# A change to a kernel

A Trainium2 kernel in raw Bass. Each change is traced through the code before it is run; then its result is given, and at the end why.

## The inputs

From the reference program:

~~~python
kernel_name = 'mk_seq_postln_d2_jaxref_r8_50f977'
~~~

The reference program's inputs, by name, type and shape:

~~~text
L0_attn_x: float32 [8, 512, 128]
L0_attn_Wq: float32 [128, 128]
L0_attn_Wm: float32 [128, 128]
L0_attn_W1: float32 [128, 256]
L0_attn_W2: float32 [256, 128]
L0_attn_g1: float32 [128]
L0_attn_b1: float32 [128]
L0_attn_g2: float32 [128]
L0_attn_b2: float32 [128]
L0_ffn_router_w: float32 [64, 128]
L0_ffn_w_gate: float32 [64, 128, 96]
L0_ffn_w_up: float32 [64, 128, 96]
L0_ffn_w_down: float32 [64, 96, 128]
L0_ffn_ws_gate_up: float32 [128, 192]
L0_ffn_ws_down: float32 [96, 128]
L1_attn_ln_w: float32 [128]
L1_attn_ln_b: float32 [128]
L1_attn_Wh: float32 [128, 512]
L1_attn_bh: float32 [512]
L1_attn_Wqk: float32 [128, 128]
L1_attn_bqk: float32 [128]
L1_attn_qk_w: float32 [4, 128]
L1_attn_qk_b: float32 [4, 128]
L1_attn_rel_table: float32 [32]
L1_attn_Wout: float32 [256, 128]
L1_attn_bout: float32 [128]
L1_ffn_Wg: float32 [8, 128]
L1_ffn_W1: float32 [8, 512, 128]
L1_ffn_b1: float32 [8, 512]
L1_ffn_Wo: float32 [128, 256]
L1_ffn_bo: float32 [128]
~~~

## The kernel

This version passes the check below. Parts that the changes do not touch are left out, as marked.

~~~python
import numpy as np
import concourse.bass as bass
from concourse import mybir
from contextlib import ExitStack
F32 = mybir.dt.float32
F32R = mybir.dt.float32r
I32 = mybir.dt.int32
U32 = mybir.dt.uint32
ALU = mybir.AluOpType
ACT = mybir.ActivationFunctionType
AX = mybir.AxisListType
P = 128
B, L, D = 8, 512, 128
T = B * L
NT = L // P
PAIRS = B // 2
# ... lines 17 to 23 left out
NKEY = T * K0N
NEG = -3.0e38
G, HID, QK = 32, 256, 128
BIAS_SCALE = float(QK) ** 0.5
NBUCKET, MAXDIST = 32, 128
# ... lines 29 to 34 stand in the diff
    return ap.unsqueeze(len(shape) - 1).broadcast_to(shape)
def bcast_mid(ap, n):
    return ap.unsqueeze(1).broadcast_to([ap.shape[0], n, ap.shape[1]])
def bucket_runs():
    exact = NBUCKET // 2
    runs = []
    for n in range(G):
# ... lines 42 to 45 left out
                            * np.float32(NBUCKET - exact))
            b = min(b, NBUCKET - 1)
        if runs and runs[-1][2] == b:
            runs[-1] = (runs[-1][0], runs[-1][1] + 1, b)
        else:
            runs.append((n, 1, b))
    return runs
class StageC:
    def __init__(self, nc, sb, sem, region):
        self.nc = nc
        keep = {}
        def k(name, shape, dt=F32):
            keep[name] = sb("c_" + name, shape, dt)
# ... lines 59 to 63 left out
        k("wout", [P, 2, D]); k("wo", [P, H1]); k("woT", [P, 2, D])
# ... lines 65 to 78 left out
    def buffers(self, sb):
# ... lines 80 to 101 left out
        self.contrib_loaded, self.out_stored = self.sem("contrib_loaded"), [self.sem(f"out_stored{u}") for u in range(2)]
        self.w1_loaded = [self.sem(f"w1_loaded{q}") for q in range(2)]
        self.s = {n: self.sem("c_" + n) for n in """w1_mm w1_hi w1_lo sum_step y st_r mv_r rz_step r12 z zT_mm zh zl
            v_mm gate_mm qk_mm sig5 prod5 quads diag_mm t1 t2 atd off_mm off2 av_mm go w_mm y3 st_a mv_a rs_step rf_step rs_a x3
            x3T_mm x3h x3l lg_mm gate_step sig_d combT_mm combT cb_mm b_mm a_mm sig g gc acc out_mm y4 st_f mv_f rs_f outb""".split()}
    def setup_sync(self, sp):
# ... lines 108 to 119 left out
        for dst, src in loads:
            sp.dma_start(dst, src).then_inc(self.setup_loaded, 16)
# ... lines 122 to 159 left out
        chain(g.tensor_copy(k["sel"][:, :, :], k["sel_f"][:, :, :]))
        g.tensor_copy(k["bout_hi"][:, :], k["bout"][:, :, :].rearrange("o j d -> o (j d)"))
        chain(g.tensor_copy(k["bo_hi"][:, :], k["bo16"][:, :]))
        g.tensor_tensor(k["bout_lo"][:, :], k["bout"][:, :, :].rearrange("o j d -> o (j d)"), k["bout_hi"][:, :].bitcast(F32), ALU.subtract)
        chain(g.tensor_tensor(k["bo_lo"][:, :], k["bo16"][:, :], k["bo_hi"][:, :].bitcast(F32), ALU.subtract))
# ... lines 165 to 186 left out
        t, k, bank = self.nc.tensor, self.k, self.bank
# ... lines 188 to 200 left out
    def setup_act(self, act):
        a, k, bank = self.nc.scalar, self.k, self.bank
        act.wait_ge(self.setup_cols, 1)
        a.copy(k["cols"][:, :], bank[3][:, 0:NROWS])
        a.copy(k["woT"][:, :, :], bank[3][:, 128:128 + 2 * D].rearrange("p (h d) -> p h d", h=2)).then_inc(self.act_setup, 1)
        act.wait_ge(self.setup_cols, 2)
        a.copy(k["vb"][:, :], bank[7][0:1, 0:HID])
        a.copy(k["bcols"][:, :], bank[3][:, 0:3]).then_inc(self.act_setup, 1)
    @staticmethod
# ... lines 210 to 221 stand in the diff
        self.load_contrib(sp, 0)
        for q in range(4):
            if q >= 2:
# ... lines 225 to 247 stand in the diff
        src = self.contrib_view[r] if isinstance(r, int) else self.contrib_view[bass.ds(r, 1)].rearrange("o p j d -> (o p) j d")
        sp.dma_start(self.b["c"][:, :, :], src).then_inc(self.contrib_loaded, 16)
    def store_out(self, sp, f, u):
        dst = self.out_view[f] if isinstance(f, int) else self.out_view[bass.ds(f, 1)].rearrange("o p j d -> (o p) j d")
        sp.dma_start(dst, self.b[f"outb{u}"][:, :].rearrange("p (j d) -> p j d", d=D)).then_inc(self.out_stored[u], 16)
    def pool(self, pool):
        g, b, s, k = self.nc.gpsimd, self.b, self.s, self.k
        def rstd(name, n, step, at, done):
            var = b["mv_" + name][:, :].rearrange("p (j t) -> p j t", t=2)[:, :, 1]
            pool.wait_ge(s["mv_" + name], n)
            g.tensor_tensor(b["rs_" + name][:, :], var, k["eps"][:, :], ALU.add).then_inc(s[step], 1)
            pool.wait_ge(s[step], at)
            g.tensor_tensor(b["rs_" + name][:, :], b["rs_" + name][:, :], k["mhalf"][:, :], ALU.pow).then_inc(s[done], 1)
        def add_expert(f, e):
            pool.wait_ge(s["gc"], 8 * f + (e + 1))
# ... lines 263 to 277 stand in the diff
                pool.wait_ge(s["sum_step"], 3 * r + 2)
                if not (isinstance(r, int) and r == 0):
# ... lines 280 to 285 stand in the diff
            if f is not None:
                add_expert(f, 3)
                add_expert(f, 4)
            if r is not None:
                n = r + 1
                rstd("r", n, "rz_step", 6 * r + 1, "rz_step")
                var = b["mv_r"][:, :].rearrange("p (j t) -> p j t", t=2)[:, :, 1]
                pool.wait_ge(s["rz_step"], 6 * r + 2)
                g.tensor_tensor(b["rq"][:, :], b["rs_r"][:, :], b["rs_r"][:, :], ALU.mult).then_inc(s["rz_step"], 1)
                pool.wait_ge(s["rz_step"], 6 * r + 3)
                g.tensor_tensor(b["rq"][:, :], b["rq"][:, :], var, ALU.mult).then_inc(s["rz_step"], 1)
                pool.wait_ge(s["rz_step"], 6 * r + 4)
                g.tensor_tensor(b["rq"][:, :], b["rq"][:, :], k["eps"][:, :], ALU.add).then_inc(s["rz_step"], 1)
                pool.wait_ge(s["rz_step"], 6 * r + 5)
                g.tensor_tensor(b["rq"][:, :], b["rq"][:, :], k["mhalf"][:, :], ALU.pow).then_inc(s["rz_step"], 1)
                pool.wait_ge(s["rz_step"], 6 * r + 6)
                g.tensor_tensor(b["rz"][:, :], b["rq"][:, :], b["rs_r"][:, :], ALU.mult).then_inc(s["r12"], 1)
            if f is not None:
                add_expert(f, 5)
            if a is not None:
                rstd("a", a + 1, "rs_step", a + 1, "rs_a")
# ... lines 307 to 313 stand in the diff
        cols, SIG = k["cols"], ACT.Sigmoid
        X, Y, Z = bank[5], bank[6], bank[7]
        for q in range(8):
            act.wait_ge(s["w1_mm"], q + 1)
            a_.copy(b["w1_hi"][:, q, :], bank[q % 4][:, :]).then_inc(s["w1_hi"], 1)
        def gate(a, step, src, bias=None):
            if step >= 2:
                act.wait_ge(s["prod5"], 5 * a + (step - 1))
            kw = {} if bias is None else {"bias": bias}
            a_.activation(b[f"sgt{step % 2}"][:, :], src[:, :], SIG, **kw).then_inc(s["sig5"], 1)
        def sig(f, kk):
            e, h = divmod(kk, 2)
            act.wait_ge(s["b_mm"], 16 * f + (kk + 1))
            if kk >= 2:
# ... lines 328 to 370 stand in the diff
        cols = k["cols"]
        X, Y, Z = bank[5], bank[6], bank[7]
        for q in range(8):
            dve.wait_ge(s["w1_hi"], q + 1)
            v.tensor_tensor(b["w1_lo"][:, q, :], bank[q % 4][:, :], b["w1_hi"][:, q, :].bitcast(F32), ALU.subtract).then_inc(s["w1_lo"], 1)
        v.memset(self.landing(), 0.0).then_inc(s["y4"], 1)
        for u in range(2):
            v.memset(self.landing(), 0.0).then_inc(self.out_stored[u], 16)
        dve.wait_ge(self.setup_pool, self.pool_done)
        def stats(name, src, n):
            st = b["st_" + name][:, :].rearrange("p (j t) -> p j t", t=6)
            mv = b["mv_" + name][:, :].rearrange("p (j t) -> p j t", t=2)
            for j in range(NT):
                ins = v.bn_stats(st[:, j, :], src[:, j * D:(j + 1) * D])
            ins.then_inc(s["st_" + name], 1)
            dve.wait_ge(s["st_" + name], n)
            v.memset(self.landing(), 0.0)
            for j in range(NT):
                ins = v.bn_aggr(mv[:, j, :], st[:, j, :])
            ins.then_inc(s["mv_" + name], 1)
        def norm(name, dst, src, rs, done):
            mv = b["mv_" + name][:, :].rearrange("p (j t) -> p j t", t=2)
            for j in range(NT):
                ins = v.tensor_scalar(dst[:, j * D:(j + 1) * D], src[:, j * D:(j + 1) * D], mv[:, j, 0:1], rs[:, j:j + 1], ALU.subtract, ALU.mult)
            if done is not None:
                ins.then_inc(done, 1)
        def prod(a, step, src, dst, bias=None):
            dve.wait_ge(s["sig5"], 5 * a + (step + 1))
            sg = b[f"sgt{step % 2}"][:, :]
            if bias is None:
                v.tensor_tensor(dst, src[:, :], sg, ALU.mult).then_inc(s["prod5"], 1)
            else:
                v.scalar_tensor_tensor(out=dst, in0=src[:, :], scalar=bias, in1=sg, op0=ALU.add, op1=ALU.mult).then_inc(s["prod5"], 1)
        def half(f, kk):
            e, h = divmod(kk, 2)
            dve.wait_ge(s["sig"], 16 * f + (kk + 1))
            dve.wait_ge(s["a_mm"], 16 * f + (kk + 1))
            if h == 0 and e >= 3:
                dve.wait_ge(s["acc"], 7 * f + (e - 2))
            col = 21 + 4 * e + h
            v.scalar_tensor_tensor(out=b[f"g{e % 2}"][:, h, :], in0=bank[2 * (kk % 2) + 1][:, :], scalar=cols[:, col:col + 1],
                                   in1=b[f"sg{kk % 2}"][:, :], op0=ALU.add, op1=ALU.mult).then_inc(s["g"], 1)
        def weigh(f, e):
            dve.wait_ge(s["g"], 16 * f + (2 * e + 2))
            dve.wait_ge(s["cb_mm"], 8 * f + (e + 1))
            dst = b["acc"] if e == 0 else b[f"g{e % 2}"]
            v.tensor_tensor(dst[:, :, :], b[f"g{e % 2}"][:, :, :], bcast_mid(bank[4][:, :], 2), ALU.mult).then_inc(s["gc"], 1)
        def gating(a, ua):
            done = [0]
            def link(ins):
                done[0] += 1
                ins.then_inc(s["gate_step"], 1)
                dve.wait_ge(s["gate_step"], GATE_STEPS * a + done[0])
            def t3(n):
                return b[n][:, :].rearrange("p (j e) -> p j e", e=E1)
            dve.wait_ge(s["lg_mm"], a + 1)
            link(v.tensor_copy(b["lgs"][:, :], Z[:, 0:NT * E1]))
            v.memset(self.landing(), 0.0)
            for j in range(NT):
                ins = v.max(t3("top")[:, j, :], t3("lgs")[:, j, :])
            link(ins)
            link(v.tensor_tensor(t3("dif"), t3("top"), bcast_last(t3("top")[:, :, 0], E1), ALU.subtract))
            v.memset(self.landing(), 0.0)
            for j in range(NT):
                ins = v.max_index(b["idx"][:, 8 * j:8 * j + 8], t3("top")[:, j, :], t3("lgs")[:, j, :])
            link(ins)
            link(v.tensor_copy(b["idxf"][:, :], b["idx"][:, :]))
            idxf = t3("idxf")
            iota = bcast_mid(k["iota8"][:, :], NT)
            v.tensor_tensor(t3("m0"), iota, bcast_last(idxf[:, :, 0], E1), ALU.is_equal)
            link(v.tensor_tensor(t3("m1"), iota, bcast_last(idxf[:, :, 1], E1), ALU.is_equal))
            dve.wait_ge(s["sig_d"], a + 1)
            link(v.reciprocal(b["s2"][:, :], b["s2"][:, :]))
            link(v.tensor_tensor(b["s1"][:, :], b["s1"][:, :], b["s2"][:, :], ALU.mult))
            link(v.tensor_reduce(b["zsum"][:, :], t3("s1"), AX.X, ALU.add))
            link(v.reciprocal(b["zsum"][:, :], b["zsum"][:, :]))
            link(v.tensor_tensor(b["p01"][:, :, :], t3("s1")[:, :, 0:2], bcast_last(b["zsum"][:, :], 2), ALU.mult))
            link(v.scalar_tensor_tensor(out=b["den"][:, :], in0=b["p01"][:, :, 0], scalar=1e-9, in1=b["p01"][:, :, 1], op0=ALU.add, op1=ALU.add))
            link(v.reciprocal(b["den"][:, :], b["den"][:, :]))
            link(v.tensor_tensor(b["p01"][:, :, :], b["p01"][:, :, :], bcast_last(b["den"][:, :], 2), ALU.mult))
            v.tensor_tensor(t3("m0"), t3("m0"), bcast_last(b["p01"][:, :, 0], E1), ALU.mult)
            link(v.tensor_tensor(t3("m1"), t3("m1"), bcast_last(b["p01"][:, :, 1], E1), ALU.mult))
            link(v.tensor_tensor(b["m0"][:, :], b["m0"][:, :], b["m1"][:, :], ALU.add))
            ch = b["ch"][:, :].rearrange("p (j e) -> p j e", e=16)
            link(v.tensor_copy(b["chr"][:, :], b["m0"][:, :]))
# ... lines 456 to 483 stand in the diff
                        v.tensor_tensor(ml, Y[:, :].rearrange("p (j i) -> p j i", i=P), bcast_mid(k["ltmask"][:, :], NT), ALU.mult)
                        dve.wait_ge(s["t1"], a + 1)
# ... lines 486 to 531 stand in the diff
        X, Y, Z = bank[5], bank[6], bank[7]
        ident = self.ident
        def split3(dst, w_hi, w_lo, x_hi, x_lo, start=True, stop=True):
            t.matmul(dst, w_hi, x_hi, start=start, stop=False)
            t.matmul(dst, w_hi, x_lo, start=False, stop=False)
            return t.matmul(dst, w_lo, x_hi, start=False, stop=stop)
        pe.wait_ge(self.y_sb, EP)
        for q in range(8):
# ... lines 540 to 544 left out
            for c in range(4):
                o = ((q % 2) * 4 + c) * D
                ins = t.transpose(bank[q % 4][:, c * P:(c + 1) * P], src[:, o:o + D], ident[:, :])
            ins.then_inc(s["w1_mm"], 1)
        pe.wait_ge(s["w1_lo"], 8)
        pe.wait_ge(self.setup_pool, self.pool_done)
# ... lines 551 to 582 stand in the diff
                            tok = slice(j * P, (j + 1) * P)
                            t.matmul(dst, k["ones"][:, :], k["vb_hi"][:, :], start=True, stop=False)
# ... lines 585 to 598 stand in the diff
                            t.matmul(X[:, tok], b["qk"][:, tok], b["qq"][:, tok], start=True, stop=True)
                            ins = t.matmul(Y[:, tok], b["lk"][:, tok], b["lq"][:, tok], start=True, stop=True)
                        ins.then_inc(s["diag_mm"], 1)
                        t.matmul(Z[:, 0:384], b["lk"][:, 0:P], b["lq"][:, P:L], start=True, stop=True)
# ... lines 603 to 609 stand in the diff
                            c = slice(h * P, (h + 1) * P)
                            t.matmul(dst[:, P:L], b["v"][:, 0, c], b["off1"][:, 0:384], start=True, stop=False, skip_group_check=True)
                            t.matmul(dst[:, 0:P], b["v"][:, 0, c], b["t"][:, 0, :], start=False, stop=False, skip_group_check=True)
                            t.matmul(dst[:, 2 * P:L], b["v"][:, 1, c], b["off2"][:, 0:256], start=False, stop=False, skip_group_check=True)
                            t.matmul(dst[:, 3 * P:L], b["v"][:, 2, c], b["off1"][:, 384:512], start=False, stop=False, skip_group_check=True)
# ... lines 615 to 621 stand in the diff
                        for j in range(NT):
                            for h in range(2):
# ... lines 624 to 661 stand in the diff
    ctx = ExitStack()
    with ctx:
        def scope():
# ... lines 665 to 670 left out
        contrib = nc.dram_tensor("routed_rows", (NKEY, D), F32, kind="Internal").ap()
        ident = sb("ident", [P, P])
        base_all = sb("base_all", [P, B, NT * D])
        landing_all = sb("landing", [P, 96])
        cells = iter(range(96))
        def landing():
            c = next(cells)
            return landing_all[:, c:c + 1]
# ... lines 679 to 683 left out
        ZCOLS = 4096
        zeros = rows_all[:, 0:ZCOLS]
        keyT = sb("keyT", [P, T // 2], where=AB)
        cand = sb("cand", [P, CAP], where=AB)
        both = sb("both", [E0, 2 * CAP], where=AB)
# ... lines 689 to 715 left out
        S = []
        for u in range(2):
            s = {}
            for name, cols in dict(x=NT * D, xT=L, feat=NT * D, e=NT * D, featT=L, hT=2 * L, r=NT * D,
                                   lg=NT * E0, zap=NT * E0, mask=NT * E0, ex=NT * E0, incl=NT * E0,
                                   stats=12 * NT, mv=4 * NT, rstd=2 * NT, stats3=6 * NT, mv3=2 * NT, rstd3=NT,
# ... lines 722 to 733 left out
        bank = [ctx.enter_context(nc.psum_tensor(f"bank{k}", [P, 512], F32)) for k in range(8)]
# ... lines 735 to 740 left out
        s_ = {n: sem(n) for n in names}
# ... lines 742 to 746 left out
        zero_view = contrib.rearrange("(n p f) d -> n p (f d)", p=P, f=ZCOLS // D)
        NZ = NKEY * D // (P * ZCOLS)
# ... lines 749 to 793 left out
        C.bank, C.ident, C.landing, C.base_all = bank, ident, landing, base_all
# ... lines 795 to 802 left out
        def _(pool):
# ... lines 804 to 812 left out
            g.memset(zeros, 0.0).then_inc(s_["zero_tile"], 1)
# ... lines 814 to 828 left out
            pool.wait_ge(s_["weights_ready"], 16 * 11)
            g.tensor_tensor(b12_bc[:, 0, :], b12_bc[:, 0, :], b12_bc[:, 1, :], ALU.add).then_inc(s_["consts_ready"], 1)
            pool.wait_ge(s_["consts_ready"], 8)
            C.setup_pool_early(pool)
            with pool.Fori(0, PAIRS) as i:
                for u in range(2):
                    s, n = S[u], 2 * i + (u + 1)
                    pool.wait_ge(x_loaded[u], 16 * i + 16)
                    g.tensor_tensor(s["r"][:, :], s["x"][:, :], s["x"][:, :], ALU.add).then_inc(s_["xr1"], 1)
                    pool.wait_ge(s_["xr1"], n)
                    g.tensor_tensor(tiles(s["r"][:, :]), tiles(s["r"][:, :]), bcast_mid(b12_bc[:, 0, :], NT), ALU.add).then_inc(s_["xr2"], 1)
                for u in range(2):
# ... lines 841 to 843 left out
                    g.tensor_tensor(s["rstd"][:, :], var, epsc[:, :], ALU.add).then_inc(s_["var_eps"], 1)
                    pool.wait_ge(s_["var_eps"], 4 * i + (u + 1))
                    g.tensor_tensor(s["rstd"][:, :], s["rstd"][:, :], mhalf[:, :], ALU.pow).then_inc(s_["rstd1"], 1)
                for u in range(2):
# ... lines 848 to 850 left out
                    g.tensor_tensor(s["rstd3"][:, :], var, epsc[:, 0:NT], ALU.add).then_inc(s_["var_eps"], 1)
                    pool.wait_ge(s_["var_eps"], 4 * i + (u + 3))
                    g.tensor_tensor(s["rstd3"][:, :], s["rstd3"][:, :], mhalf[:, 0:NT], ALU.pow).then_inc(s_["rstd3"], 1)
                for u in range(2):
                    s, n = S[u], 2 * i + (u + 1)
                    pool.wait_ge(s_["x1T_sb"], n)
                    g.tensor_copy(x1T_all[:, bass.ds(i * L + u * (T // 2), L)], S[u]["x1T"]).then_inc(s_["x1T_kept"], 1)
# ... lines 858 to 864 left out
            with pool.Fori(0, PAIRS) as i:
# ... lines 866 to 869 left out
                for u in range(2):
                    n = 2 * i + (u + 1)
                    pool.wait_ge(s_["ysh_sb"], n)
                    pool.wait_ge(x_loaded[u], 16 * i + 16 * (PAIRS + 1))
                    g.tensor_tensor(base_all[:, bass.ds(2 * i + u, 1), :].rearrange("p o d -> p (o d)"), x1s[u], yss[u], ALU.add).then_inc(s_["base_sb"], 1)
            C.setup_pool_late(pool)
            pool.wait_ge(s_["slot_index"], 2)
            pool.wait_ge(s_["x1T_kept"], B)
            pool.wait_ge(s_["base_sb"], B + 1)
            for u in range(2):
                pool.wait_ge(xw_stored[u], 16 * PAIRS + 16)
            pool.wait_ge(s_["zeros_written"], 16 * (NZ + 1))
            for m in range(EP):
                if m >= 8:
                    pool.wait_ge(gathered[m % 8], 16 * (m // 8))
                g.indirect_dma_start(rows_all[:, m * ROW:(m + 1) * ROW], None, table,
                                     bass.IndirectOffsetOnAxis(ap=tok_row[:, m:m + 1], axis=0)).then_inc(gathered[m % 8], 16)
# ... lines 887 to 892 left out
        def _(sp):
            for u in range(2):
                sp.dma_start(tiles(S[u]["x"][:, :]), x_view[PAIRS * u]).then_inc(x_loaded[u], 16)
# ... lines 896 to 899 left out
                      (wsgu_sb[:, :], ws_gate_up), (wsd_sb[:, :], ws_down)]
            for dst, src in smalls:
                sp.dma_start(dst, src).then_inc(s_["weights_ready"], 16)
# ... lines 903 to 915 stand in the diff
                    sp.dma_start(table_view[bass.ds(i + PAIRS * u, 1)].rearrange("o p j d -> (o p) j d"), tiles(S[u]["xw"][:, :], ROW)).then_inc(xw_stored[u], 16)
            for u in range(2):
# ... lines 918 to 923 stand in the diff
            sp.wait_ge(s_["zeros_written"], 16 * (NZ + 1))
            with sp.Fori(0, PAIRS) as i:
                for u in range(2):
                    sp.wait_ge(s_["base_sb"], 2 * i + 1)
                    sp.dma_start(tiles(x1s[u]), table_view[bass.ds(2 * i + u, 1), :, :, 0:D].rearrange("o p j d -> (o p) j d")).then_inc(x_loaded[u], 16)
            C.sync(sp)
# ... lines 930 to 942 stand in the diff
            with act.Fori(0, PAIRS) as i:
                for u in range(2):
                    n = 2 * i + (u + 1)
                    act.wait_ge(s_["xT_mm"], n)
                    a.copy(S[u]["xT"][:, :], bank[4 * u][:, :]).then_inc(s_["xT_sb"], 1)
                for u in range(2):
                    s, n = S[u], 2 * i + (u + 1)
                    act.wait_ge(s_["q_mm"], n)
                    a.activation(s["e"][:, :], bank[4 * u + 1][:, :], ACT.Relu, scale=-1.0).then_inc(s_["negq"], 1)
                    a.copy(tiles(s["q"][:, :], D + 4)[:, :, 0:D], tiles(bank[4 * u + 1][:, :]))
                    act.wait_ge(s_["negq"], n)
                    a.activation(s["e"][:, :], s["e"][:, :], ACT.Exp, scale=-1.0).then_inc(s_["eq"], 1)
                for u in range(2):
                    s, n = S[u], 2 * i + (u + 1)
                    act.wait_ge(s_["featT_mm"], n)
                    a.copy(s["featT"][:, :], bank[4 * u][:, :]).then_inc(s_["featT_sb"], 1)
                for u in range(2):
                    s, n = S[u], 2 * i + (u + 1)
                    act.wait_ge(s_["msgT_mm"], n)
                    a.copy(s["msgT"][:, :], bank[4 * u][:, :]).then_inc(s_["msgT_sb"], 1)
                for u in range(2):
                    s, n = S[u], 2 * i + (u + 1)
                    act.wait_ge(s_["m2T_mm"], n)
                    a.copy(s["m2T"][:, :], bank[4 * u + 2][:, :]).then_inc(s_["m2T_sb"], 1)
# ... lines 967 to 971 left out
                for u in range(2):
                    n = 2 * i + (u + 1)
                    act.wait_ge(s_["x1T_mm"], n)
                    a.copy(S[u]["x1T"], bank[4 * u][:, :]).then_inc(s_["x1T_sb"], 1)
                for u in range(2):
                    s, n = S[u], 2 * i + (u + 1)
                    act.wait_ge(s_["lg_mm"], n)
                    a.copy(s["lg"][:, :], bank[4 * u + 1][:, 0:NT * E0]).then_inc(s_["lg_sb"], 1)
# ... lines 980 to 984 left out
                a.copy(keyT[:, bass.ds(i * L, L)], bank[3][:, :]).then_inc(s_["keyT_sb"], 1)
            for u in range(2):
                act.wait_ge(xw_stored[u], 16 * PAIRS + 16)
            act.wait_ge(s_["key_sb"], B)
# ... lines 989 to 995 left out
            act.wait_ge(s_["zeros_written"], 16 * (NZ + 1))
            with act.Fori(0, PAIRS) as i:
                for u in range(2):
# ... lines 999 to 1001 left out
                    a.copy(sus[u], bank[4 * u + 1][0:F0, :]).then_inc(s_["su_sb"], 1)
                for u in range(2):
                    n = 2 * i + (u + 1)
                    act.wait_ge(s_["ysh_mm"], n)
                    a.copy(yss[u], bank[4 * u + 2][:, :]).then_inc(s_["ysh_sb"], 1)
            C.setup_act(act)
            for m in range(EP):
                act.wait_ge(s_["xgT_mm"], m + 1)
                a.copy(xgT[m % 2][:, :], bank[m % 2][:, 0:P]).then_inc(s_["xgT_sb"], 1)
# ... lines 1011 to 1015 left out
        def _(dve):
            v = nc.vector
            v.memset(landing(), 0.0).then_inc(s_["keyT_mm"], 1)
            v.memset(landing(), 0.0).then_inc(s_["keyT_sb"], 1)
            v.memset(landing(), 0.0).then_inc(s_["base_sb"], 1)
            for u in range(2):
                v.memset(landing(), 0.0).then_inc(xw_stored[u], 16)
            dve.wait_ge(s_["consts_ready"], 8)
            with dve.Fori(0, PAIRS) as i:
                for u in range(2):
                    s, n = S[u], 2 * i + (u + 1)
                    dve.wait_ge(s_["eq"], n)
                    v.scalar_tensor_tensor(out=s["feat"][:, :], in0=bank[4 * u + 1][:, :], scalar=0.0, in1=s["e"][:, :],
                                           op0=ALU.max, op1=ALU.add).then_inc(s_["feat_sb"], 1)
# ... lines 1030 to 1034 left out
                for u in range(2):
                    s, n = S[u], 2 * i + (u + 1)
                    dve.wait_ge(s_["num_mm"], n)
                    v.tensor_scalar(s["z"][:, :], bank[4 * u + 2][:, 256:256 + NT * H0], ATTN_EPS, None, ALU.add).then_inc(s_["z_step"], 1)
# ... lines 1039 to 1046 left out
                    st = tiles(s["stats"][:, :], 6)
# ... lines 1048 to 1096 left out
                for u in range(2):
# ... lines 1098 to 1100 left out
                    lg, top = tiles(s["lg"][:, :], E0), tiles(s["top"][:, :], 8)
# ... lines 1102 to 1105 left out
                    v.tensor_tensor(tiles(s["ex"][:, :], E0), lg, bcast_last(top[:, :, 0], E0), ALU.subtract).then_inc(s_["d_sb"], 1)
# ... lines 1107 to 1110 left out
                    v.tensor_tensor(s["mask"][:, :], s["zap"][:, :], s["lg"][:, :], ALU.not_equal).then_inc(s_["pick_step"], 1)
                    dve.wait_ge(s_["pick_step"], 3 * n)
                    v.tensor_tensor_scan(s["incl"][:, :], reset[:, :], s["mask"][:, :], 0.0, ALU.mult, ALU.add).then_inc(s_["incl_sb"], 1)
                for u in range(2):
# ... lines 1115 to 1119 left out
                    v.tensor_reduce(s["esum"][:, :], tiles(s["ex"][:, :], E0), AX.X, ALU.add).then_inc(s_["soft_step"], 1)
# ... lines 1121 to 1278 left out
~~~

## The check

Each version is built for the chip and then run in the instruction-level simulator with its race detector on. The run must end, and the outputs must be finite and agree with the reference within bounds. A version can fail by a data race, a semaphore race, a deadlock, NaN or inf, wrong values, a read of memory that it has not written, or a refusal by the build. The simulator fills memory that was never written with NaN and refuses most reads of bytes that still belong to an earlier tile.

## Change 1, to the kernel above

~~~diff
--- before.py
+++ after.py
@@ -29,6 +29,7 @@
 E1, H1 = 8, 256
 MASKED = -1e30
 NROWS = 5 + 4 + 4 + E1 + 4 * E1
+AT = dict(zT=1, v=3, gate=4, qk=5, sim=7, av=8, w=10, x3=12, x3T=13, lg=14, y=9, x2=14)
 GATE_STEPS = 18
 def bcast_last(ap, n):
     shape = list(ap.shape) + [n]
@@ -210,12 +211,15 @@
     def bodies(eng, body):
         body(eng, 0, 1, r=0)
         body(eng, 1, 0, r=1, a=0)
-        with eng.Fori(0, (B - 2) // 2) as i:
+        body(eng, 0, 1, r=2, a=1, f=0)
+        with eng.Fori(0, (B - 4) // 2) as i:
             k = 2 * i
-            body(eng, 0, 1, r=k + 2, a=k + 1, f=k)
-            body(eng, 1, 0, r=k + 3, a=k + 2, f=k + 1)
-        body(eng, 0, 1, a=B - 1, f=B - 2)
-        body(eng, 1, 0, f=B - 1)
+            body(eng, 1, 0, r=k + 3, a=k + 2, f=k + 1, t=k)
+            body(eng, 0, 1, r=k + 4, a=k + 3, f=k + 2, t=k + 1)
+        body(eng, 1, 0, r=B - 1, a=B - 2, f=B - 3, t=B - 4)
+        body(eng, 0, 1, a=B - 1, f=B - 2, t=B - 3)
+        body(eng, 1, 0, f=B - 1, t=B - 2)
+        body(eng, 0, 1, t=B - 1)
     def sync(self, sp):
         b, s = self.b, self.s
         sp.wait_ge(self.rows_scattered, 16 * EP)
@@ -225,23 +229,14 @@
                 sp.wait_ge(s["w1_mm"], 2 * (q - 1))
             dst = b[f"g{q % 2}"][:, :, :].rearrange("p h l -> p (h l)").rearrange("p (n d) -> p n d", d=D)
             sp.dma_start(dst, self.inputs["W1e"][2 * q:2 * q + 2].rearrange("e (c p) d -> p (e c) d", p=P)).then_inc(self.w1_loaded[q % 2], 16)
-        def body(sp, ur, ua, r=None, a=None, f=None):
+        def body(sp, ur, ua, r=None, a=None, f=None, t=None):
             if r is not None and not (isinstance(r, int) and r == B - 1):
                 sp.wait_ge(s["sum_step"], 3 * r + 3)
                 self.load_contrib(sp, r + 1)
-            if f is not None:
-                sp.wait_ge(s["outb"], f + 1)
-                self.store_out(sp, f, ur)
-        body(sp, 0, 1, r=0)
-        body(sp, 1, 0, r=1, a=0)
-        with sp.Fori(0, (B - 4) // 2) as i:
-            k = 2 * i
-            body(sp, 0, 1, r=k + 2, a=k + 1, f=k)
-            body(sp, 1, 0, r=k + 3, a=k + 2, f=k + 1)
-        body(sp, 0, 1, r=B - 2, a=B - 3, f=B - 4)
-        body(sp, 1, 0, r=B - 1, a=B - 2, f=B - 3)
-        body(sp, 0, 1, a=B - 1, f=B - 2)
-        body(sp, 1, 0, f=B - 1)
+            if t is not None:
+                sp.wait_ge(s["outb"], t + 1)
+                self.store_out(sp, t, ua)
+        self.bodies(sp, body)
         for u in range(2):
             sp.wait_ge(self.out_stored[u], 16 * (B // 2) + 16)
     def load_contrib(self, sp, r):
@@ -263,15 +258,15 @@
             if e >= 2:
                 pool.wait_ge(s["acc"], 7 * f + (e - 1))
             g.tensor_tensor(b["acc"][:, :, :], b["acc"][:, :, :], b[f"g{e % 2}"][:, :, :], ALU.add).then_inc(s["acc"], 1)
-        def body(pool, ur, ua, r=None, a=None, f=None):
+        def body(pool, ur, ua, r=None, a=None, f=None, t=None):
+            c = b["c"]
+            if r is not None:
+                pool.wait_ge(self.contrib_loaded, 16 * r + 16)
+                g.tensor_tensor(c[:, :, 0:512], c[:, :, 0:512], c[:, :, 512:1024], ALU.add).then_inc(s["sum_step"], 1)
+            if t is not None:
+                rstd("f", t + 1, "rf_step", t + 1, "rs_f")
             if f is not None:
                 add_expert(f, 1)
-            if r is not None:
-                c = b["c"]
-                pool.wait_ge(self.contrib_loaded, 16 * r + 16)
-                g.tensor_tensor(c[:, :, 0:512], c[:, :, 0:512], c[:, :, 512:1024], ALU.add).then_inc(s["sum_step"], 1)
-            if f is not None:
-                add_expert(f, 2)
             if r is not None:
                 pool.wait_ge(s["sum_step"], 3 * r + 1)
                 g.tensor_tensor(c[:, :, 0:256], c[:, :, 0:256], c[:, :, 256:512], ALU.add).then_inc(s["sum_step"], 1)
@@ -280,6 +275,9 @@
                     pool.wait_ge(s["z"], r)
                 yv = b["y"][:, :].rearrange("p (j d) -> p j d", d=D)
                 g.tensor_tensor(yv, c[:, :, 0:128], c[:, :, 128:256], ALU.add).then_inc(s["sum_step"], 1)
+            if f is not None:
+                add_expert(f, 2)
+            if r is not None:
                 pool.wait_ge(s["sum_step"], 3 * r + 3)
                 bs = self.base_all[:, r, :] if isinstance(r, int) else self.base_all[:, bass.ds(r, 1), :].rearrange("p o d -> p (o d)")
                 g.tensor_tensor(b["y"][:, :], b["y"][:, :], bs, ALU.add).then_inc(s["y"], 1)
@@ -307,7 +305,6 @@
             if f is not None:
                 add_expert(f, 6)
                 add_expert(f, 7)
-                rstd("f", f + 1, "rf_step", f + 1, "rs_f")
         self.bodies(pool, body)
     def act(self, act):
         a_, b, s, k, bank = self.nc.scalar, self.b, self.s, self.k, self.bank
@@ -328,43 +325,42 @@
                 act.wait_ge(s["g"], 16 * f + (kk - 1))
             col = 21 + 4 * e + 2 + h
             a_.activation(b[f"sg{kk % 2}"][:, :], bank[2 * (kk % 2)][:, :], SIG, bias=cols[:, col:col + 1]).then_inc(s["sig"], 1)
-        def body(act, ur, ua, r=None, a=None, f=None):
+        def body(act, ur, ua, r=None, a=None, f=None, t=None):
             uf = ur
-            for e in range(E1 + 1):
-                if f is not None and e < E1:
-                    sig(f, 2 * e)
+            for q in range(2 * E1):
+                if f is not None:
+                    sig(f, q)
+                if f is not None and q == 1:
+                    act.wait_ge(s["combT_mm"], f + 1)
+                    a_.copy(b[f"combT{uf}"][:, :], X[0:16, :]).then_inc(s["combT"], 1)
                 if a is not None:
-                    if e == 0:
+                    if q == AT["zT"]:
                         act.wait_ge(s["zT_mm"], a + 1)
                         a_.copy(b["zh"][:, :], X[:, :]).then_inc(s["zh"], 1)
-                    if e == 1:
+                    if q == AT["v"]:
                         act.wait_ge(s["v_mm"], a + 1)
                         gate(a, 0, Y)
                         gate(a, 1, Z)
-                    if e == 2:
+                    if q == AT["gate"]:
                         act.wait_ge(s["gate_mm"], 2 * a + 1)
                         gate(a, 2, X, k["bcols"][:, 0:1])
                         act.wait_ge(s["gate_mm"], 2 * a + 2)
                         gate(a, 3, Y, k["bcols"][:, 1:2])
-                    if e == 3:
+                    if q == AT["qk"]:
                         act.wait_ge(s["qk_mm"], a + 1)
                         gate(a, 4, Z, k["bcols"][:, 2:3])
-                    if e == 4:
+                    if q == AT["sim"]:
                         act.wait_ge(s["off_mm"], 2 * a + 1)
                         a_.copy(b["off1"][:, :], Z[:, :])
                         act.wait_ge(s["off_mm"], 2 * a + 2)
                         a_.copy(b["off2"][:, :], X[:, 0:256]).then_inc(s["off2"], 1)
-                    if e == 7:
+                    if q == AT["x3T"]:
                         act.wait_ge(s["x3T_mm"], a + 1)
                         a_.copy(b[f"x3h{ua}"][:, :], Y[:, :]).then_inc(s["x3h"], 1)
-                    if e == 8:
-                        act.wait_ge(s["gate_step"], GATE_STEPS * a + 3)
-                        a_.activation(b["s1"][:, :], b["dif"][:, :], SIG)
-                        a_.activation(b["s2"][:, :], b["dif"][:, :], SIG, scale=-1.0).then_inc(s["sig_d"], 1)
-                        act.wait_ge(s["combT_mm"], a + 1)
-                        a_.copy(b[f"combT{ua}"][:, :], X[0:16, :]).then_inc(s["combT"], 1)
-                if f is not None and e < E1:
-                    sig(f, 2 * e + 1)
+            if a is not None:
+                act.wait_ge(s["gate_step"], GATE_STEPS * a + 3)
+                a_.activation(b["s1"][:, :], b["dif"][:, :], SIG)
+                a_.activation(b["s2"][:, :], b["dif"][:, :], SIG, scale=-1.0).then_inc(s["sig_d"], 1)
         self.bodies(act, body)
     def dve(self, dve):
         v, b, s, k, bank = self.nc.vector, self.b, self.s, self.k, self.bank
@@ -456,28 +452,41 @@
             v.tensor_copy(ch[:, :, 0:E1], t3("chr").bitcast(F32))
             link(v.tensor_tensor(ch[:, :, E1:16], t3("m0"), t3("chr").bitcast(F32), ALU.subtract))
             assert done[0] == GATE_STEPS
-        def body(dve, ur, ua, r=None, a=None, f=None):
-            for e in range(E1 + 1):
-                if f is not None and e < E1:
-                    half(f, 2 * e)
+        def body(dve, ur, ua, r=None, a=None, f=None, t=None):
+            for q in range(2 * E1):
+                if f is not None:
+                    half(f, q)
+                    if q % 2:
+                        weigh(f, q // 2)
+                if t is not None:
+                    if q == 0:
+                        dve.wait_ge(s["out_mm"], t + 1)
+                        v.tensor_tensor(b["y4"][:, :], b[f"x3{ua}"][:, :], bank[4][:, :], ALU.add).then_inc(s["y4"], 1)
+                        dve.wait_ge(s["y4"], t + 2)
+                        v.memset(self.landing(), 0.0)
+                        stats("f", b["y4"], t + 1)
+                    if q == 2:
+                        dve.wait_ge(s["rs_f"], t + 1)
+                        dve.wait_ge(self.out_stored[ua], 8 * (t - ua) + 16)
+                        norm("f", b[f"outb{ua}"], b["y4"], b["rs_f"], s["outb"])
                 if a is not None:
-                    if e == 0:
+                    if q == AT["zT"]:
                         dve.wait_ge(s["zh"], a + 1)
                         v.tensor_tensor(b["zl"][:, :], X[:, :], b["zh"][:, :].bitcast(F32), ALU.subtract).then_inc(s["zl"], 1)
-                    if e == 1:
+                    if q == AT["v"]:
                         prod(a, 0, Y, b["v"][:, 0:2, :].rearrange("p j e -> p (j e)"))
                         prod(a, 1, Z, b["v"][:, 2:4, :].rearrange("p j e -> p (j e)"))
-                    if e == 2:
+                    if q == AT["gate"]:
                         prod(a, 2, X, b["gateT"][:, 0, :], k["bcols"][:, 0:1])
                         prod(a, 3, Y, b["gateT"][:, 1, :], k["bcols"][:, 1:2])
-                    if e == 3:
+                    if q == AT["qk"]:
                         prod(a, 4, Z, b["qkT"][:, :], k["bcols"][:, 2:3])
                         dve.wait_ge(s["prod5"], 5 * a + 5)
                         for n, w, o in (("qq", k["quadw"][:, 0:1], k["quadb"][:, 0:1]), ("lq", k["quadw"][:, 1:2], k["quadb"][:, 1:2]),
                                         ("qk", cols[:, 7:8], cols[:, 11:12]), ("lk", cols[:, 8:9], cols[:, 12:13])):
                             ins = v.tensor_scalar(b[n][:, :], b["qkT"][:, :], w, o, ALU.mult, ALU.add)
                         ins.then_inc(s["quads"], 1)
-                    if e == 4:
+                    if q == AT["sim"]:
                         dve.wait_ge(s["diag_mm"], a + 1)
                         t_, ml = b["t"][:, :, :], b["ml"][:, :, :]
                         v.tensor_tensor(t_, X[:, :].rearrange("p (j i) -> p j i", i=P), bcast_mid(k["biasT"][:, :], NT), ALU.add).then_inc(s["t1"], 1)
@@ -486,46 +495,33 @@
                         v.scalar_tensor_tensor(out=t_, in0=t_, scalar=0.0, in1=t_, op0=ALU.max, op1=ALU.mult).then_inc(s["t2"], 1)
                         dve.wait_ge(s["t2"], a + 1)
                         v.tensor_tensor(t_, t_, ml, ALU.add).then_inc(s["atd"], 1)
-                    if e == 5:
+                    if q == AT["av"]:
                         for h, src in ((0, Y), (1, Z)):
                             dve.wait_ge(s["av_mm"], 2 * a + (h + 1))
                             v.tensor_tensor(b["goT"][:, h, :], src[:, :], b["gateT"][:, h, :], ALU.mult).then_inc(s["go"], 1)
-                    if e == 6:
+                    if q == AT["w"]:
                         dve.wait_ge(s["w_mm"], a + 1)
                         v.scalar_tensor_tensor(out=b["y3"][:, :], in0=b[f"x2{ua}"][:, :], scalar=2.0, in1=X[:, :], op0=ALU.mult, op1=ALU.add).then_inc(s["y3"], 1)
                         dve.wait_ge(s["y3"], a + 1)
                         v.memset(self.landing(), 0.0)
                         stats("a", b["y3"], a + 1)
-                    if e == 7:
+                    if q == AT["x3"]:
                         dve.wait_ge(s["rs_a"], a + 1)
                         norm("a", b[f"x3{ua}"], b["y3"], b["rs_a"], s["x3"])
-                    if e == 8:
+                    if q == AT["x3T"]:
                         dve.wait_ge(s["x3h"], a + 1)
                         v.tensor_tensor(b[f"x3l{ua}"][:, :], Y[:, :], b[f"x3h{ua}"][:, :].bitcast(F32), ALU.subtract).then_inc(s["x3l"], 1)
-                    if e == 8:
-                        gating(a, ua)
                 if r is not None:
-                    if e == 5:
+                    if q == AT["y"]:
                         dve.wait_ge(s["y"], r + 1)
                         v.memset(self.landing(), 0.0)
                         stats("r", b["y"], r + 1)
-                    if e == 7:
+                    if q == AT["x2"]:
                         dve.wait_ge(s["r12"], r + 1)
                         norm("r", b[f"x2{ur}"], b["y"], b["rs_r"], None)
                         norm("r", b[f"z{ur}"], b["y"], b["rz"], s["z"])
-                if f is not None and e < E1:
-                    half(f, 2 * e + 1)
-                    weigh(f, e)
-            if f is not None:
-                uf = ur
-                dve.wait_ge(s["out_mm"], f + 1)
-                v.tensor_tensor(b["y4"][:, :], b[f"x3{uf}"][:, :], bank[4][:, :], ALU.add).then_inc(s["y4"], 1)
-                dve.wait_ge(s["y4"], f + 2)
-                v.memset(self.landing(), 0.0)
-                stats("f", b["y4"], f + 1)
-                dve.wait_ge(s["rs_f"], f + 1)
-                dve.wait_ge(self.out_stored[uf], 8 * (f - uf) + 16)
-                norm("f", b[f"outb{uf}"], b["y4"], b["rs_f"], s["outb"])
+            if a is not None:
+                gating(a, ua)
         self.bodies(dve, body)
     def pe(self, pe):
         t, b, s, k, bank = self.nc.tensor, self.b, self.s, self.k, self.bank
@@ -551,32 +547,51 @@
         def up(f, uf, kk):
             e, h = divmod(kk, 2)
             xh, xl = b[f"x3h{uf}"][:, :], b[f"x3l{uf}"][:, :]
-            if h == 0:
-                if e == 0:
-                    pe.wait_ge(s["combT"], f + 1)
-                    pe.wait_ge(s["y4"], f + 1)
-                else:
-                    pe.wait_ge(s["gc"], 8 * f + e)
-                t.matmul(bank[4][:, :], k["sel"][:, e, :], b[f"combT{uf}"][:, :], start=True, stop=True).then_inc(s["cb_mm"], 1)
             for part, o, done in (("b", H1, "b_mm"), ("a", 0, "a_mm")):
                 if kk >= 2:
                     pe.wait_ge(s["sig" if part == "b" else "g"], 16 * f + (kk - 1))
                 w = slice(o + h * P, o + (h + 1) * P)
                 split3(bank[2 * (kk % 2) + (part == "a")][:, :], b["w1_hi"][:, e, w], b["w1_lo"][:, e, w], xh, xl).then_inc(s[done], 1)
-        def body(pe, ur, ua, r=None, a=None, f=None):
+        def spread(f, uf, e):
+            if e == 0:
+                pe.wait_ge(s["combT"], f + 1)
+                pe.wait_ge(s["y4"], f + 1)
+            else:
+                pe.wait_ge(s["gc"], 8 * f + e)
+            t.matmul(bank[4][:, :], k["sel"][:, e, :], b[f"combT{uf}"][:, :], start=True, stop=True).then_inc(s["cb_mm"], 1)
+        def body(pe, ur, ua, r=None, a=None, f=None, t=None):
+            t_, t = t, self.nc.tensor
             uf = ur
             zh, zl = b["zh"], b["zl"]
             hi, lo = k["wh_hi"], k["wh_lo"]
-            for e in range(E1 + 1):
-                if f is not None and e < E1:
-                    up(f, uf, 2 * e)
+            for q in range(2 * E1):
+                if f is not None:
+                    up(f, uf, q)
+                if t_ is not None and q == 0:
+                    pe.wait_ge(s["acc"], 7 * t_ + 7)
+                    cb = b[f"combT{ua}"]
+                    for j in range(NT):
+                        tok = slice(j * P, (j + 1) * P)
+                        dst = bank[4][:, j * D:(j + 1) * D]
+                        t.matmul(dst, cb[:, tok], k["bo_hi"][:, :], start=True, stop=False)
+                        t.matmul(dst, cb[:, tok], k["bo_lo"][:, :], start=False, stop=False)
+                        t.matmul(dst, b["acc"][:, 0, tok], k["woT"][:, 0, :], start=False, stop=False)
+                        ins = t.matmul(dst, b["acc"][:, 1, tok], k["woT"][:, 1, :], start=False, stop=True)
+                    ins.then_inc(s["out_mm"], 1)
+                if f is not None and q == 0:
+                    pe.wait_ge(s["gate_step"], GATE_STEPS * f + GATE_STEPS)
+                    for j in range(NT):
+                        ins = t.transpose(X[0:16, j * P:(j + 1) * P], b["ch"][:, j * 16:(j + 1) * 16], ident[:, :])
+                    ins.then_inc(s["combT_mm"], 1)
+                if f is not None and q % 2:
+                    spread(f, uf, q // 2)
                 if a is not None:
-                    if e == 0:
+                    if q == AT["zT"]:
                         pe.wait_ge(s["z"], a + 1)
                         for j in range(NT):
                             ins = t.transpose(X[:, j * P:(j + 1) * P], b[f"z{ua}"][:, j * D:(j + 1) * D], ident[:, :])
                         ins.then_inc(s["zT_mm"], 1)
-                    if e == 1:
+                    if q == AT["v"]:
                         pe.wait_ge(s["zl"], a + 1)
                         for j in range(NT):
                             dst = (Y, Z)[j // 2][:, (j % 2) * HID:(j % 2 + 1) * HID]
@@ -585,14 +600,14 @@
                             t.matmul(dst, k["ones"][:, :], k["vb_lo"][:, :], start=False, stop=False)
                             ins = split3(dst, zh[:, tok], zl[:, tok], hi[:, 0:HID], lo[:, 0:HID], start=False)
                         ins.then_inc(s["v_mm"], 1)
-                    if e == 2:
+                    if q == AT["gate"]:
                         split3(X[:, :], hi[:, HID:HID + P], lo[:, HID:HID + P], zh[:, :], zl[:, :]).then_inc(s["gate_mm"], 1)
                         pe.wait_ge(s["prod5"], 5 * a + 1)
                         split3(Y[:, :], hi[:, HID + P:2 * HID], lo[:, HID + P:2 * HID], zh[:, :], zl[:, :]).then_inc(s["gate_mm"], 1)
-                    if e == 3:
+                    if q == AT["qk"]:
                         pe.wait_ge(s["prod5"], 5 * a + 2)
                         split3(Z[:, :], hi[:, 2 * HID:], lo[:, 2 * HID:], zh[:, :], zl[:, :]).then_inc(s["qk_mm"], 1)
-                    if e == 4:
+                    if q == AT["sim"]:
                         pe.wait_ge(s["quads"], a + 1)
                         for j in range(NT):
                             tok = slice(j * P, (j + 1) * P)
@@ -603,7 +618,7 @@
                         t.matmul(Z[:, 384:512], b["lk"][:, 2 * P:3 * P], b["lq"][:, 3 * P:L], start=True, stop=True).then_inc(s["off_mm"], 1)
                         pe.wait_ge(s["t1"], a + 1)
                         t.matmul(X[:, 0:256], b["lk"][:, P:2 * P], b["lq"][:, 2 * P:L], start=True, stop=True).then_inc(s["off_mm"], 1)
-                    if e == 5:
+                    if q == AT["av"]:
                         pe.wait_ge(s["atd"], a + 1)
                         pe.wait_ge(s["off2"], a + 1)
                         for h, dst in ((0, Y), (1, Z)):
@@ -615,7 +630,7 @@
                             for j in range(1, NT):
                                 ins = t.matmul(dst[:, j * P:(j + 1) * P], b["v"][:, j, c], b["t"][:, j, :], start=False, stop=(j == NT - 1), skip_group_check=True)
                             ins.then_inc(s["av_mm"], 1)
-                    if e == 6:
+                    if q == AT["w"]:
                         t.matmul(X[:, :], k["ones"][:, :], k["bout_hi"][:, :], start=True, stop=False, skip_group_check=True)
                         t.matmul(X[:, :], k["ones"][:, :], k["bout_lo"][:, :], start=False, stop=False, skip_group_check=True)
                         pe.wait_ge(s["go"], 2 * a + 2)
@@ -624,38 +639,18 @@
                                 ins = t.matmul(X[:, j * D:(j + 1) * D], b["goT"][:, h, j * P:(j + 1) * P], k["wout"][:, h, :],
                                                start=False, stop=(h == 1), skip_group_check=True)
                         ins.then_inc(s["w_mm"], 1)
-                    if e == 7:
+                    if q == AT["x3T"]:
                         pe.wait_ge(s["x3"], a + 1)
                         for j in range(NT):
                             ins = t.transpose(Y[:, j * P:(j + 1) * P], b[f"x3{ua}"][:, j * D:(j + 1) * D], ident[:, :])
                         ins.then_inc(s["x3T_mm"], 1)
-                    if e == 8:
+                    if q == AT["lg"]:
                         pe.wait_ge(s["x3l"], a + 1)
                         xh, xl = b[f"x3h{ua}"], b[f"x3l{ua}"]
                         for j in range(NT):
                             tok = slice(j * P, (j + 1) * P)
                             ins = split3(Z[:, j * E1:(j + 1) * E1], xh[:, tok], xl[:, tok], k["wg_hi"][:, :], k["wg_lo"][:, :])
                         ins.then_inc(s["lg_mm"], 1)
-                if f is not None and e < E1:
-                    up(f, uf, 2 * e + 1)
-            if f is not None:
-                pe.wait_ge(s["gc"], 8 * f + 8)
-                cb = b[f"combT{uf}"]
-                for j in range(NT):
-                    tok = slice(j * P, (j + 1) * P)
-                    dst = bank[4][:, j * D:(j + 1) * D]
-                    t.matmul(dst, cb[:, tok], k["bo_hi"][:, :], start=True, stop=False)
-                    t.matmul(dst, cb[:, tok], k["bo_lo"][:, :], start=False, stop=False)
-                    if j == 0:
-                        pe.wait_ge(s["acc"], 7 * f + 7)
-                    t.matmul(dst, b["acc"][:, 0, tok], k["woT"][:, 0, :], start=False, stop=False)
-                    ins = t.matmul(dst, b["acc"][:, 1, tok], k["woT"][:, 1, :], start=False, stop=True)
-                ins.then_inc(s["out_mm"], 1)
-            if a is not None:
-                pe.wait_ge(s["gate_step"], GATE_STEPS * (a + 1))
-                for j in range(NT):
-                    ins = t.transpose(X[0:16, j * P:(j + 1) * P], b["ch"][:, j * 16:(j + 1) * 16], ident[:, :])
-                ins.then_inc(s["combT_mm"], 1)
         self.bodies(pe, body)
 def build(nc, x_in, Wq, Wm, W1, W2, g1, b1, g2, b2, router_w, w_gate, w_up, w_down, ws_gate_up, ws_down,
           ln_w, ln_b, Wh, bh, Wqk, bqk, qk_w, qk_b, rel_table, Wout, bout, Wg, W1e, b1e, Wo, bo, out):
@@ -903,13 +898,13 @@
             C.setup_sync(sp)
             sp.wait_ge(s_["zero_tile"], 1)
             sp.dma_start(table[T:T + 1, :], zeros[0:1, 0:ROW]).then_inc(s_["zeros_written"], 16)
-            for k in range(NZ // 2):
-                sp.dma_start(zero_view[k], zeros).then_inc(s_["zeros_written"], 16)
             with sp.Fori(0, PAIRS - 1) as i:
                 for u in range(2):
                     sp.wait_ge(s_["xT_mm"], 2 * i + u + 1)
                     sp.wait_ge(s_["xr1"], 2 * i + u + 1)
                     sp.dma_start(tiles(S[u]["x"][:, :]), x_view[bass.ds(i + (PAIRS * u + 1), 1)].rearrange("o p j d -> (o p) j d")).then_inc(x_loaded[u], 16)
+                for k in range(2):
+                    sp.dma_start(zero_view[bass.ds(2 * i + k, 1)].rearrange("o p f -> (o p) f"), zeros).then_inc(s_["zeros_written"], 16)
                 for u in range(2):
                     sp.wait_ge(s_["x1_sb"], 2 * i + u + 1)
                     sp.wait_ge(s_["w_sb"], 2 * i + u + 1)
@@ -918,6 +913,8 @@
                 sp.wait_ge(s_["x1_sb"], 2 * (PAIRS - 1) + u + 1)
                 sp.wait_ge(s_["w_sb"], 2 * (PAIRS - 1) + u + 1)
                 sp.dma_start(table_view[PAIRS - 1 + PAIRS * u], tiles(S[u]["xw"][:, :], ROW)).then_inc(xw_stored[u], 16)
+            for k in range(2 * (PAIRS - 1), NZ):
+                sp.dma_start(zero_view[k], zeros).then_inc(s_["zeros_written"], 16)
             C.setup_sync_skew(sp)
             for u in range(2):
                 sp.wait_ge(xw_stored[u], 16 * PAIRS + 16)
@@ -930,13 +927,12 @@
         @block.scalar
         def _(act):
             a = nc.scalar
+            act.wait_ge(s_["weights_ready"], 16 * 11)
             n = 2 * EP_EARLY
             act.dma_start(wgu_e[:, :, 0, :], w_gate[0:n].rearrange("e p f -> p e f")).then_inc(s_["early_weights"], 16)
             act.dma_start(wgu_e[:, :, 1, :], w_up[0:n].rearrange("e p f -> p e f")).then_inc(s_["early_weights"], 16)
             act.dma_start(wd_e[:, :, :], w_down[0:n].rearrange("e p f -> p e f")).then_inc(s_["early_weights"], 16)
             act.wait_ge(s_["zero_tile"], 1)
-            for k in range(NZ // 2, NZ):
-                act.dma_start(zero_view[k], zeros).then_inc(s_["zeros_written"], 16)
             act.wait_ge(s_["rwT_mm"], 1)
             a.copy(rwT[:, :], bank[2][:, 0:E0]).then_inc(s_["rwT_sb"], 1)
             act.wait_ge(s_["consts_ready"], 8)
~~~

### Trace

1. Hunks in order.
 - `AT` gives the q slots 0..15 of attention, y and x2 work.
 - `bodies` adds a fourth stage `t`, one body after `f`, and shrinks the loop to two trips.
 - SP now uses `bodies` and stores for `t` from `outb{ua}`.
 - Pool moves the first c sum to the front, `rstd("f")` to stage t, and `add_expert(f, 2)` after the third sum.
 - ACT and DVE walk q = 0..15. The combT copy moves to stage f at q 1, the final norm to stage t, and gating to the body's end.
 - PE splits the bank 4 broadcast out of `up` into `spread`. It moves the output matmuls (bank 4) and ch transposes (X, bank 5) to q 0 of the next body, and drops the wait `s["gc"], 8 * f + 8`.
 - The zero DMAs all go to SP, partly inside its loop. ACT's early weight loads wait on `weights_ready`.

2. Stage indices and slots. The calls give (r,a,f,t) = (0), (1,0), (2,1,0). The loop gives (3,2,1,0), (4,3,2,1), (5,4,3,2), (6,5,4,3). The tail is (7,6,5,4), (-,7,6,5), (-,-,7,6), (-,-,-,7). For r=3, ur=1; a=2 has ua=0; f=1 has uf=1; t=0 has ua=0. All parities match. SP loads r+1 up to 7, because r=6 is a register value and r=7 is the integer skipped. The store threshold `8 * (t - ua) + 16` is 16 for t=0 and 1, and 24+16=40 - 8 = 32 for t=3 (8*2+16). Closed.

3. Names in the PE body: `t_, t = t, self.nc.tensor` restores the engine name. `up`, `spread` and `split3` read the outer `t`. DVE's local `t_` for `b["t"]` does not touch parameter `t`. Closed.

4. Can stage t and stage f wait on each other? PE q 0 issues `up(f,0)`, then waits `acc >= 7t+7`, which Pool posted in the previous body. It then waits `gate_step >= 18f+18`, from DVE's previous gating. DVE q 0 does `half(f,0)`, then waits `out_mm`. It raises y4 to t+2 = f+1, exactly what `spread(f,0)` waits for at q 1. ACT copies combT at q 1 after the PE transposes of q 0. Pool's `rstd("f")` follows mv_f from DVE q 0 and serves DVE q 2. No cycle here.

5. Middle slots. DVE `half(f,8)` needs acc 7f+2; Pool's `add_expert(f,2)` needs gc of e=2, given at q 5. Stats r at q 9 need `y`, which follows that expert. At q 10 and 12, acc 7f+3 and 7f+4 come from experts 3 and 4, both before Pool waits mv_r. At q 14, acc 7f+5 needs expert 5, whose gc comes at q 11 and whose rz chain follows mv_r from q 9. rs_a, for DVE q 12, follows mv_a from q 10 and expert 5. x3T at q 13 and lg at q 14 follow in order. No deadlock.

6. Bank 4 and X. Output matmuls wait acc 7t+7, which implies gc of e=7, so `weigh(t,7)` has finished reading bank 4. `spread(f,0)` waits y4 f+1, so DVE has read the output. zT writes X at q 1 after `spread` waited combT, so ACT has read X. `acc` is rewritten by `weigh(f,0)` after DVE waited `out_mm`. Closed.

7. Banks 0 to 3 across the body boundary. `up` writes `bank[2 * (kk % 2) + (part == "a")]` and waits only `if kk >= 2`. The question is what holds back kk=0 of f=1 after kk=14 of f=0, both in banks 0 and 1.
 - The readers of kk=14 are ACT `sig(0,14)` on bank 0, raising sig to 15, and DVE `half(0,14)` on bank 1, raising g to 15.
 - In body f=0, PE's q 15 is `up(0,15)`, waiting sig >= 14 and g >= 14. Then `spread(0,7)` waits gc >= 7. DVE gives gc 7 in `weigh(0,6)` at q 13, before `half(0,14)`.
 - lg at q 14 waits `x3l`, which DVE posts at q 13, also before `half(0,14)`.
 - In body f=1, PE's first instructions are `up(1,1,0)`: kk=0, so no wait. The waits `acc >= 7` and `gate_step >= 18` stand after it.
 - The old code ended body f with `pe.wait_ge(s["gc"], 8 * f + 8)`, implying g 16, and also waited combT and y4 before kk=0. All are now gone or behind `up(f,0)`.

8. Could another chain give the order? The highest values PE has seen are sig 14, g 14 and gc 7. No later ACT or DVE increment is awaited before the bank 0 write. The x3h/x3l operands of f=1 were covered by the x3l wait, which precedes the reads in question. So PE's writes to banks 0 and 1 are unordered with ACT's read of bank 0 and DVE's read of bank 1. The six matmuls of `up(0,15)` may usually fill the gap, but duration is no order. The Trainium skill's PSUM page says that engines touching one bank and quadrant together collide and must be semaphore-guarded. The same gap recurs at each boundary f to f+1.

9. Does ACT have the same gap with `sg0`? `sig(1,0)` overwrites sg0, read by `half(0,14)`. ACT ends its body with `gate_step >= 18a+3`, whose increments DVE makes after `half(0,15)`; the skill describes VectorE's queue as strict FIFO. Every f body followed by another f has an `a`, so this closes. `up(1,1)` on banks 2 and 3 comes after the acc wait, hence after g 16, and closes too.

10. Zero DMAs: one table row, then 2 per trip for three trips, then `range(6, NZ)`. That is NZ+1 increments of 16, matching `16 * (NZ + 1)`. The dynamic view index 2i+k covers 0..5. ACT's `weights_ready >= 16 * 11` is the threshold Pool also uses, and the visible smalls are issued before SP's `zero_tile` wait. Some setup lines are left out; nothing printed contradicts this.

11. Weighing. Waits are live and values in the data flow are consistent, so neither a deadlock nor a read of unwritten memory appears. The unguarded reuse of banks 0 and 1 at `up(f+1, 0)` against `sig(f,14)` and `half(f,14)` is a missing order in the code on every schedule. The race detector is expected to report it at the boundary from f=0 to f=1. The remaining doubt is whether the detector needs the accesses to come closer in time.

Verdict before the run: it fails with a data race (chance of passing: 14 in 100).

### Result

The version failed with a data race.

~~~text
PsumBankConflict: PSUM bank conflict (core 0): PE WRITE(bank0) and the earlier Activation READ(bank0) both use PSUM bank 0, partitions 0-31, and nothing orders them: the earlier instruction is Activation instruction #252 and engine PE is only synchronized with Activation instructions through #251.
Prior Instruction I-1622 : ACT Activation wait:S[c_g]>=13 out=[dt.float32@c_sg0_set:[[512, 128], [1, 512]]] in=[dt.float32@bank0_set:[[512, 128], [1, 512]], dt.float32@c_cols_set+51:[[53, 128], [1, 1]], 1, 0] func=ActivationFunctionType.Sigmoid  update:S[c_sig]++1
Current Instruction I-5126 :  PE Matmult out=[dt.float32@bank0_set:[[512, 128], [1, 512]]] in=[dt.float32r@c_x3h1_set:[[512, 128], [1, 512]], dt.float32r@c_w1_hi_set+256:[[4096, 128], [1, 128]]] start_tensor_calc=True stop_tensor_calc=False tile_size=(128, 128) tile_position=(0, 0) 
~~~

## Trying a fix

Step 7 found it: I-1622 is `sig(0,14)` reading bank 0, I-5126 the first matmul of `up(1,1,0)`; ACT #252 is unordered. The same boundary slip exposes `g0`: `half(f+1,0)` overwrites it without awaiting `add_expert(f,6)`, because `out_mm` is awaited only afterwards.

~~~diff
--- before.py
+++ after.py
@@ -402,4 +402,6 @@
             dve.wait_ge(s["sig"], 16 * f + (kk + 1))
             dve.wait_ge(s["a_mm"], 16 * f + (kk + 1))
+            if kk == 0 and not (isinstance(f, int) and f == 0):
+                dve.wait_ge(s["acc"], 7 * (f - 1) + 6)
             if h == 0 and e >= 3:
                 dve.wait_ge(s["acc"], 7 * f + (e - 2))
@@ -549,6 +551,6 @@
             xh, xl = b[f"x3h{uf}"][:, :], b[f"x3l{uf}"][:, :]
             for part, o, done in (("b", H1, "b_mm"), ("a", 0, "a_mm")):
-                if kk >= 2:
-                    pe.wait_ge(s["sig" if part == "b" else "g"], 16 * f + (kk - 1))
+                if kk >= 2 or not (isinstance(f, int) and f == 0):
+                    pe.wait_ge(s["sig" if part == "b" else "g"], 16 * (f - 1) + (kk + 15))
                 w = slice(o + h * P, o + (h + 1) * P)
                 split3(bank[2 * (kk % 2) + (part == "a")][:, :], b["w1_hi"][:, e, w], b["w1_lo"][:, e, w], xh, xl).then_inc(s[done], 1)
~~~

At kk=0 of f=1 PE now awaits sig 15 and g 15, covering both bank readers; for kk >= 2 the count is unchanged. DVE awaits acc 6, covering expert 6's read of `g0`. All these increments come from the previous body and need nothing from the new one, so no cycle appears. The register form `f - 1` resembles the existing `t - ua`. A further hidden boundary race is the main risk. Chance of passing: 85 in 100.

The patched version passed the check.

The pass confirms that the reported bank conflict is gone and no deadlock came in; the patched version was not run on a chip. The patch cures the fault: the first `up` of a body can no longer overlap its banks' last readers, and the change stays. Its wait at kk=1 adds nothing, since the `acc` wait before it implies those counts. The `g0` hunk rests on the code, since no run tested it alone.

## Why change 1 failed

The deciding rule is that two engines on one PSUM bank and quadrant need an order between them; it is in the message and on the Trainium skill's PSUM page. In the passing kernel, `up` at kk=0 stood behind `pe.wait_ge(s["gc"], 8 * f + 8)` at the end of the previous body, hence g 16 and ACT's reads.

That page gives PSUM_COLLISION and wrong data when accesses overlap, so a run on the chip could end with that error and wrong results; whether timing brings the accesses together there was not run.

The trace in hindsight. The trace's verdict was right. Steps 7 and 8 decided it, naming the engines, banks and boundary of the message.

Step 7 has one false number: "`acc >= 7` and `gate_step >= 18` stand after it". In body f=1 the line `GATE_STEPS * f + GATE_STEPS` gives 36; acc 7 is right.

The trace missed the `g0` gap that the try closed. Before change 1, DVE had waited `out_mm` at the end of the previous body, and with it `acc`. No run reported this gap.

Step 10 rested partly on left-out setup lines. On step 11's doubt whether the detector needs accesses close in time, the message names only a missing order; the times of the two accesses are not printed.

To carry over. When pipelined work moves across a body boundary, take the first use of each rotating buffer in the next body (here kk=0 of the banks and `g0`), whose guard skips the first rounds, and check whether a wait that still stands before it covers its last reader, or only one that was removed or now comes later.
